# A change to a kernel

A Trainium2 kernel in raw Bass. Each change is traced through the code before it is run; then its result is given, and at the end why.

## The inputs

From the reference program:

~~~python
kernel_name = 'mk_xattn_ffn_d1_seqx_r4_a8d2b6'
~~~

The reference program's inputs, by name, type and shape:

~~~text
x: float32 [16, 256, 256]
ctx_1024: float32 [16, 77, 256]
L0_xattn_w_q: float32 [256, 256]
L0_xattn_b_q: float32 [256]
L0_xattn_w_k: float32 [256, 256]
L0_xattn_b_k: float32 [256]
L0_xattn_w_v: float32 [256, 256]
L0_xattn_b_v: float32 [256]
L0_xattn_w_o: float32 [256, 256]
L0_xattn_b_o: float32 [256]
L0_ffn_router_w: float32 [256, 8]
L0_ffn_gate_w: float32 [8, 256, 1024]
L0_ffn_up_w: float32 [8, 256, 1024]
L0_ffn_down_w: float32 [8, 1024, 256]
~~~

## The kernel

This version passes the check below. Parts that the changes do not touch are left out, as marked.

~~~python
from contextlib import ExitStack
import numpy as np
import concourse.bass as bass
from concourse import mybir
from concourse.alu_op_type import AluOpType as ALU
F32 = mybir.dt.float32
F16 = mybir.dt.float16
I32 = mybir.dt.int32
U32 = mybir.dt.uint32
ACT = mybir.ActivationFunctionType
AX = mybir.AxisListType
P = 128
B, S, D = 16, 256, 256
KS = 77
H, DK = 16, 16
E, F = 8, 1024
T = B * S
KC = D // P
NT = S // P
FC = F // P
HG = 4
UNITS = NT * H // HG
VW = DK + 1
EPS = 1e-5
WS = 32.0
S_SCALE = 1.0 / (WS * WS * 4.0)
H_DOWN = 1.0 / 256.0
TS = 256
TILE = P
LEAST = 4
PAD = LEAST * TILE
TILES = 2 * T // TILE + LEAST * E
REGION = T + PAD
RW = D + E + 1
WCOLS = 3 * KC * F
PIECE = 512
PIECES = WCOLS // PIECE
EARLY_AT = (2, 6)
FIRST_WEIGHTS = (1, 2, 0)
PIECES_AT = (0, 3, 6, 9, 12)
PREPARING = 2
LOADING = 2
AHEAD = 3
HELD_FROM = 11
STEPS = 2
FS = FC // STEPS
RSQRT_SEED = 0x5F3759DF
LN_STEPS = 1 + 3 + 9 + 1
LOW_ON_ACT = (0, 1, 2, 3, 4, 5, 6)
ROUTE = 3
STAGES = 6
SCATTER = NT * 16
CHUNKS = 12
HEADS = P // DK
SPREAD = HEADS * 16
BY_SP = 5
class At:
    def __init__(self, plus, reg=None, times=0):
        self.plus, self.reg, self.times = plus, reg, times
    def __add__(self, n):
        return At(self.plus + n, self.reg, self.times)
    def __sub__(self, n):
        return self + (-n)
    def value(self, per, k=0):
        n = per * self.plus + k
        return n if self.reg is None else self.reg * (per * self.times) + n
def after(eng, sem, value):
    if not isinstance(value, int) or value > 0:
        eng.wait_ge(sem, value)
def apart(eng, passed):
    eng.sem_inc(passed, 1)
def build(nc, x, ctx_t, w_q, b_q, w_k, b_k, w_v, b_v, w_o, b_o, router_w, gate_w, up_w, down_w, out):
    rows_dram = nc.dram_tensor("expert_rows", (E * REGION, RW), F32, kind="Internal").ap()
    x_tiles = x.rearrange("(b t p) d -> b p t d", t=NT, p=P)
    out_tiles = out[0:T, :].rearrange("(b t p) d -> b p t d", t=NT, p=P)
    with ExitStack() as stack:
        def sb(name, shape, dt=F32):
            return stack.enter_context(nc.sbuf_tensor(name, shape, dt))
        def bank(name):
            return stack.enter_context(nc.psum_tensor(name, [P, 512], F32))
        def sem(name):
            return stack.enter_context(nc.semaphore(name))
        ident = sb("ident", [P, P])
        ident16 = sb("ident16", [P, P], F16)
        before = sb("before", [P, P], F16)
# ... lines 86 to 103 left out
        bv32 = sb("bv32", [KS, D])
# ... lines 105 to 121 left out
        cx_hi = sb("cx_hi", [P, KC, KS], F16)
        cx_lo = sb("cx_lo", [P, KC, KS], F16)
        k_full = sb("k_full", [P, KC, KS])
        v_full = sb("v_full", [KS, D])
# ... lines 126 to 178 left out
        ps_att, ps_a, ps_r, ps_c = banks[4:8]
# ... lines 180 to 185 left out
        ps_y = banks[4]
        ps_xt = ps_a[:, 0:KC * TILE].bitcast(F16).rearrange("p (c l s) -> p c l s", c=KC, l=2)
        passed = sem("passed")
        w_in = [sem(f"w_in{n}") for n in range(4)]
# ... lines 190 to 192 left out
        w_hi_ready = sem("w_hi_ready")
        w_lo_ready = sem("w_lo_ready")
        bias_ready = sem("bias_ready")
        const_base = sem("const_base")
# ... lines 197 to 204 left out
        q_made = sem("q_made")
        q_hi_ready = sem("q_hi_ready")
        q_lo_ready = sem("q_lo_ready")
        cx_hi_ready = sem("cx_hi_ready")
        cx_lo_ready = sem("cx_lo_ready")
        kv_made = sem("kv_made")
        kv_full = sem("kv_full")
        k_part = sem("k_part")
        v_part = sem("v_part")
        kd_ready = sem("kd_ready")
        kd_clear = sem("kd_clear")
        zero_set = sem("zero_set")
        s_made = sem("s_made")
        max_ready = sem("max_ready")
        shifted = sem("shifted")
        exp_ready = sem("exp_ready")
        p_turned = sem("p_turned")
        pt_hi_ready = sem("pt_hi_ready")
        p_rest = sem("p_rest")
        lo_by_act = sem("lo_by_act")
        lo_by_dve = sem("lo_by_dve")
        pv_made = sem("pv_made")
        inv_ready = sem("inv_ready")
        att_ready = sem("att_ready")
        at_turned = sem("at_turned")
# ... lines 230 to 280 left out
        def load_expert(eng, e):
            for m, w in enumerate((gate_w, up_w)):
                eng.dma_start(e_stage[:, m * KC * F:(m + 1) * KC * F].rearrange("p (c f) -> p c f", c=KC),
                              w[bass.ds(e, 1), :, :].rearrange("a (c p) f -> p (a c) f", p=P)).then_inc(e_in, 16)
            eng.dma_start(e_stage[:, 2 * KC * F:].rearrange("p (c d) -> p c d", c=FC),
                          down_w[bass.ds(e, 1), :, :].rearrange("a (c p) d -> p (a c) d", p=P)).then_inc(e_in, 16)
        def chunk_of_second(eng, n):
            m, k = divmod(n, CHUNKS // 3)
            cols = slice(n * PIECE, (n + 1) * PIECE)
            if m < 2:
                c, half = divmod(k, 2)
                eng.dma_start(e_stage[:, cols], (gate_w, up_w)[m][1, c * P:(c + 1) * P, half * PIECE:(half + 1) * PIECE]).then_inc(e1_in, 16)
            else:
                rows_of = PIECE // D * P
                eng.dma_start(e_stage[:, cols].rearrange("p (c d) -> p c d", d=D),
                              down_w[1, k * rows_of:(k + 1) * rows_of, :].rearrange("(c p) d -> p c d", p=P)).then_inc(e1_in, 16)
        def landed(eng, j, plus=0):
            for half in scattered:
                after(eng, half, j.value(SCATTER, plus))
        def rows_at(j):
            return 2 if j.reg is None and j.plus == B - 1 else j.plus % 2
        def spread_key(eng, par, h):
            own = slice(h * DK, (h + 1) * DK)
            eng.dma_start(k_diag[own, par, :, :, h, :], k_parts[own]).then_inc(kd_ready, 16)
        def batches(eng, body, last_rounds):
            for first in range(STAGES):
                body(*[At(first - stage) if first >= stage else None for stage in range(STAGES)])
            with eng.Fori(0, (B - STAGES) // 2) as k:
                for odd in range(2):
                    body(*[At(STAGES + odd - stage, k, 2) for stage in range(STAGES)])
            for first in range(B, B + 2):
                body(*[At(first - stage) if first - stage < B else None for stage in range(STAGES)])
            last_rounds(At(B - 1), At(B - 2), At(B - 3))
        def early_pieces(n):
            first, end = EARLY_AT
            per = PIECES // (end - first)
            if n and n.reg is None and first <= n.plus < end:
                return range((n.plus - first) * per, (n.plus - first + 1) * per)
            return ()
        def is_first(j):
            return bool(j) and j.reg is None and j.plus == 0
        def ps_x(j):
            return ps_c if is_first(j) else ps_a
        def unit(c, b, a, u):
            at, v = (c, u + UNITS) if u < 0 else (b, u) if u < UNITS else (a, u - UNITS)
            return (at, v) if at else None
        def low_done(eng, i, u):
            back, v = divmod(u, UNITS)
            on_act = v in LOW_ON_ACT
            done = [w for w in range(v + 1) if (w in LOW_ON_ACT) == on_act]
            per = len(LOW_ON_ACT) if on_act else UNITS - len(LOW_ON_ACT)
            after(eng, lo_by_act if on_act else lo_by_dve, i.value(per, per * back + len(done)))
        def of_act(u):
            return len([w for w in LOW_ON_ACT if w <= u])
        def pieces_at(j, s):
            n = j * STEPS + s
            return range(PIECES_AT[n], PIECES_AT[n + 1])
        def tile_count(eng, e):
            least = LEAST if e else AHEAD + LOADING
            return eng.value_load(tiles_i[0:1, e:e + 1], min_val=least, max_val=T // TILE)
        @block.sync
        def _(sp):
            weights = (w_q, w_k, w_v, w_o)
            def load_weight(n):
                sp.dma_start(w_stage[:, n, :, :], weights[n].rearrange("(c p) e -> p c e", p=P)).then_inc(w_in[n], 16)
# ... lines 346 to 350 left out
            sp.dma_start(bk[:], b_k).then_inc(r_in, 16)
            sp.dma_start(bv[:], b_v.partition_broadcast(KS)).then_inc(r_in, 16)
            sp.dma_start(bo[:], b_o.partition_broadcast(1)).then_inc(r_in, 16)
            sp.dma_start(r_stage[:], router_w.rearrange("(c p) e -> p c e", p=P)).then_inc(r_in, 16)
            load_weight(3)
            sp.dma_start(xres[:], x_tiles[0]).then_inc(xres_in, 16)
            def load_a(j):
                after(sp, xn_ready, j.value(NT))
                sp.dma_start(xin[:], x_tiles[bass.ds(j.value(1), 1)].rearrange("a p t d -> p (a t) d")).then_inc(x_in, 16)
                after(sp, cx_lo_ready, j.value(1))
                sp.dma_start(cx[:], ctx_t[bass.ds(j.value(1), 1)].rearrange("a (c p) k -> p (a c) k", p=P)).then_inc(cx_in, 16)
            def store_c(j):
                after(sp, x2_ready, j.value(1, 1))
                sp.dma_start(out_tiles[bass.ds(j.value(1), 1)].rearrange("a p t d -> p (a t) d"), x2[:]).then_inc(x2_out, 16)
            def load_c(j):
                after(sp, x2_ready, j.value(1))
                sp.dma_start(xres[:], x_tiles[bass.ds(j.value(1), 1)].rearrange("a p t d -> p (a t) d")).then_inc(xres_in, 16)
            def spread_keys(j, heads=range(HEADS)):
                after(sp, k_part, j.value(2, 2))
                apart(sp, passed)
                after(sp, s_made, j.value(UNITS, -UNITS))
                apart(sp, passed)
                for h in heads:
                    spread_key(sp, j.plus % 2, h)
            def round_of(j):
                load_a(j)
                spread_keys(j - 1)
                store_c(j - 3)
                load_c(j - 2)
# ... lines 380 to 390 left out
            def load_second(chunks):
                for n in chunks:
                    after(sp, e1_in, 16 * n)
                    chunk_of_second(sp, n)
            def load_rows(g):
                after(sp, raw_free, g)
                sp.dma_start(raw[:], rows_dram[g * TILE:(g + 1) * TILE, :]).then_inc(raw_in, 16)
# ... lines 398 to 412 left out
            def pad_expert(e):
                at = sp.value_load(pad_i[0:1, e:e + 1], min_val=0, max_val=E * REGION - PAD)
                sp.dma_start(rows_dram[bass.ds(at, PAD), :].rearrange("(s p) w -> p s w", p=P),
                             pads[:]).then_inc(pad_out, 16)
# ... lines 417 to 444 left out
        def _(pe):
            def three(dst, a_hi, a_lo, b_hi, b_lo, chunks, ends=True):
                for c in range(chunks):
                    pe.matmul(dst, a_hi(c), b_hi(c), start=c == 0, stop=False)
                    pe.matmul(dst, a_hi(c), b_lo(c), start=False, stop=False)
                    mm = pe.matmul(dst, a_lo(c), b_hi(c), start=False, stop=ends and c == chunks - 1)
                return mm
            def first_use(j, sem, value):
                if j.reg is None and j.plus == 0:
                    pe.wait_ge(sem, value)
            def turn_x(j):
                after(pe, xn_ready, j.value(NT, NT))
                if not is_first(j):
                    after(pe, kv_full, j.value(KC + 1, KC + 1))
                for t in range(NT):
                    for c in range(KC):
                        mm = pe.transpose(ps_x(j)[:, c * S + t * P:c * S + (t + 1) * P], xn[:, t, c * P:(c + 1) * P], ident[:])
                mm.then_inc(xt_turned, 1)
            def project_kv(j):
                after(pe, cx_lo_ready, j.value(1, 1))
                after(pe, q_lo_ready, j.value(KC))
                after(pe, kv_full, j.value(KC + 1))
                first_use(j, w_lo_ready, 2)
                for m in range(KC):
                    three(ps_a[:, m * KS:(m + 1) * KS],
                          lambda c: w_hi[:, 1, c, m * P:(m + 1) * P], lambda c: w_lo[:, 1, c, m * P:(m + 1) * P],
                          lambda c: cx_hi[:, c, :], lambda c: cx_lo[:, c, :], KC)
                three(ps_a[0:KS, KC * KS:KC * KS + D], lambda c: cx_hi[:, c, :], lambda c: cx_lo[:, c, :],
                      lambda c: w_hi[:, 2, c, :], lambda c: w_lo[:, 2, c, :], KC).then_inc(kv_made, 1)
            def project_q(j):
                after(pe, xt_lo_ready, j.value(1, 1))
                first_use(j, w_lo_ready, 3)
                for m in range(KC):
                    mm = three(ps_x(j)[:, m * S:(m + 1) * S],
                               lambda c: w_hi[:, 0, c, m * P:(m + 1) * P], lambda c: w_lo[:, 0, c, m * P:(m + 1) * P],
                               lambda c: xt_hi[:, c, :], lambda c: xt_lo[:, c, :], KC)
                mm.then_inc(q_made, 1)
            def score(i, par, u):
                t, v = divmod(u, UNITS // NT)
                m, half = divmod(v, 2)
                if u == 0:
                    after(pe, q_lo_ready, i.value(KC, KC))
                    after(pe, kd_ready, i.value(SPREAD, SPREAD))
                after(pe, shifted, i.value(UNITS, u - 1))
                keys = [k_diag[:, par, l, m, half * HG:(half + 1) * HG, :].rearrange("p h k -> p (h k)") for l in range(2)]
                three(ps_score[u % 2][:, 0:HG * KS],
                      lambda c: q_hi[:, par, m, t * P:(t + 1) * P], lambda c: q_lo[:, par, m, t * P:(t + 1) * P],
                      lambda c: keys[0], lambda c: keys[1], 1).then_inc(s_made, 1)
            def turn_probs(i, u):
                after(pe, exp_ready, i.value(UNITS, u + 1))
                low_done(pe, i, u - 2)
                for h in range(HG):
                    mm = pe.matmul(ps_probs[u % 2][0:KS, h * P:(h + 1) * P], probs[:, u % 2, h, :], ident[:], is_transpose=True,
                                   start=h == 0, stop=h == HG - 1)
                mm.then_inc(p_turned, 1)
            def take_high(i, u):
                after(pe, pt_hi_ready, i.value(UNITS, u + 1))
                pe.matmul(ps_probs[u % 2][0:KS, :], minus16[0:KS, 0:KS], pt_hi[:, u % 2, :],
                          start=False, stop=True, skip_group_check=True).then_inc(p_rest, 1)
            def weigh_values(i, par, u):
# ... lines 505 to 510 left out
                for g in range(HG):
                    h = v * HG + g
                    mm = three(ps_att[:, h * VW:(h + 1) * VW],
                               lambda c: pt_hi[:, u % 2, g * P:(g + 1) * P], lambda c: pt_lo[:, u % 2, g * P:(g + 1) * P],
                               lambda c: v_parts[:, par, 0, h, :], lambda c: v_parts[:, par, 1, h, :], 1)
                mm.then_inc(pv_made, 1)
            def turn_att(j):
                after(pe, att_ready, j.value(NT, NT))
                after(pe, x2_ready, j.value(1))
                for t in range(NT):
                    for c in range(KC):
                        mm = pe.transpose(ps_c[:, c * S + t * P:c * S + (t + 1) * P], att[:, t, c * P:(c + 1) * P], ident[:])
                mm.then_inc(at_turned, 1)
            def project_o(j):
                after(pe, at_lo_ready, j.value(1, 1))
                first_use(j, w_lo_ready, 4)
                first_use(j, bo_ready, 5)
                for t in range(NT):
                    mm = three(ps_c[:, t * D:(t + 1) * D],
                               lambda c: at_hi[:, c, t * P:(t + 1) * P], lambda c: at_lo[:, c, t * P:(t + 1) * P],
                               lambda c: w_hi[:, 3, c, :], lambda c: w_lo[:, 3, c, :], KC, False)
                    mm = pe.matmul(ps_c[:, t * D:(t + 1) * D], row_ones[:], bo_parts[:], start=False, stop=True)
                mm.then_inc(o_made, 1)
            def turn_x2(r, par):
                after(pe, row_ready, r.value(2, 2))
                after(pe, slots_ready, r.value(1))
                parts = rows[:, par, :, 0:D].bitcast(F16)
                for c in range(KC):
                    for l in range(2):
                        for t in range(NT):
                            mm = pe.transpose(ps_x2t[:, c, l, t * P:(t + 1) * P],
                                              parts[:, t, l * D + c * P:l * D + (c + 1) * P], ident16[:])
                mm.then_inc(x2_turned, 1)
            def router(r):
                after(pe, x2t_ready, r.value(1, 1))
                first_use(r, w_lo_ready, 5)
                for t in range(NT):
                    mm = three(ps_logits[:, t, :],
                               lambda c: x2t[:, c, 0, t * P:(t + 1) * P], lambda c: x2t[:, c, 1, t * P:(t + 1) * P],
                               lambda c: r_hi[:, c, :], lambda c: r_lo[:, c, :], KC)
                mm.then_inc(logits_made, 1)
            def ranks(r):
                after(pe, both_ready, r.value(1, 1))
                pe.matmul(ps_ranks[0], before[:], both16[:, 0, :], start=True, stop=True)
                pe.matmul(ps_ranks[1], before[:], both16[:, 1, :], start=True, stop=False)
                pe.matmul(ps_ranks[1], ones16[:], both16[:, 0, :], start=False, stop=True)
                pe.matmul(ps_ranks[2], ones16[:], both16[:, 0, :], start=True, stop=False)
                pe.matmul(ps_ranks[2], ones16[:], both16[:, 1, :], start=False, stop=True).then_inc(ranks_made, 1)
            pe.wait_ge(const_ready, 9)
            def body(n, a, b, c, r, z):
                extra = {0: [(z, ranks)],
                         1: [(not is_first(a) and a, turn_x), (c, turn_att)],
                         2: [(a, project_q)],
                         6: [(is_first(n) and n, turn_x)],
                         3: [(c, project_o)],
                         4: [(r, lambda r: turn_x2(r, r.plus % 2))],
                         5: [(r, router)],
                         7: [(n, project_kv)]}
                for u in range(UNITS):
                    if at := unit(c, b, a, u + 2):
                        score(at[0], at[0].plus % 2, at[1])
                    if (at := unit(c, b, a, u - 1)) and at[1] in LOW_ON_ACT:
                        take_high(*at)
                    if at := unit(c, b, a, u - 2):
                        weigh_values(at[0], at[0].plus % 2, at[1])
                    if b:
                        turn_probs(b, u)
                    for at, stage in extra.get(u, []):
                        if at:
                            stage(at)
            def turn_rows(g):
                pe.wait_ge(raw_in, g * 16 + 16)
                parts = raw[:, 0:D].bitcast(F16)
                for c in range(KC):
                    for l in range(2):
                        mm = pe.transpose(ps_xt[:, c, l, :], parts[:, l * D + c * P:l * D + (c + 1) * P], ident16[:])
                mm.then_inc(xg_turned, 1)
            def gate_up(g, parity, s, part=range(FS)):
                if s == 0 and part[0] == 0:
                    pe.wait_ge(xg_ready, g + 1)
                for k in part:
                    f = s * FS + k
                    for m, dst in ((0, ps_gate[s]), (1, ps_up[s])):
                        at = lambda c: m * KC * F + c * F + f * P
                        mm = three(dst[:, k * TILE:(k + 1) * TILE],
                                   lambda c: e_hi[:, parity, at(c):at(c) + P], lambda c: e_lo[:, parity, at(c):at(c) + P],
                                   lambda c: xg[:, c, 0, :], lambda c: xg[:, c, 1, :], KC)
                if part[-1] == FS - 1:
                    mm.then_inc(gu_made, 1)
            def down(g, parity, s, back=0, part=range(FS)):
                pe.wait_ge(h_lo_ready, g * STEPS + (s + 1 - back * STEPS))
                if s == 0 and part[0] == 0:
                    after(pe, y_ready, g)
                for k in part:
                    f = s * FS + k
                    at = 2 * KC * F + f * D
                    pe.matmul(ps_y[:, 0:D], h_hi[:, f, :], e_hi[:, parity, at:at + D], start=f == 0, stop=False)
                    pe.matmul(ps_y[:, 0:D], h_hi[:, f, :], e_lo[:, parity, at:at + D], start=False, stop=False)
                    mm = pe.matmul(ps_y[:, 0:D], h_lo[:, f, :], e_hi[:, parity, at:at + D], start=False, stop=f == FC - 1)
                if s == STEPS - 1 and part[-1] == FS - 1:
                    mm.then_inc(y_made, 1)
            def tile(g, parity, parity_before, follows, goes_on):
                gate_up(g, parity, 0)
                if follows:
                    down(g, parity_before, 1, 1)
                if goes_on:
                    turn_rows(g + 1)
                gate_up(g, parity, 1)
                down(g, parity, 0)
# ... lines 620 to 674 left out
        def _(act):
            def split_weight(n):
                act.wait_ge(w_in[n], 16)
                act.activation(w_hi[:, n, :, :], w_stage[:, n, :, :], ACT.Copy, scale=WS).then_inc(w_hi_ready, 1)
            def split_later():
                split_weight(3)
                act.wait_ge(r_in, 80)
                act.activation(r_hi[:], r_stage[:], ACT.Copy, scale=WS).then_inc(w_hi_ready, 1)
                act.wait_ge(bias_ready, 6)
            def clear_keys(par):
                act.wait_ge(zero_set, 1)
                act.activation(k_diag[:, par].rearrange("p l c h k -> p (l c h k)"),
                               zero[:].broadcast_to([P, 2 * KC * HEADS * KS]), ACT.Copy).then_inc(kd_clear, 1)
            def spread_half():
                act.wait_ge(kd_clear, 1)
                act.wait_ge(k_part, 2)
                for h in range(BY_SP, HEADS):
                    spread_key(act, 0, h)
# ... lines 693 to 695 left out
            def split_x(j):
                after(act, xt_turned, j.value(1, 1))
                after(act, q_made, j.value(1))
                act.activation(xt_hi[:].rearrange("p c s -> p (c s)"), ps_x(j)[:], ACT.Copy).then_inc(xt_hi_ready, 1)
            def split_q(j, par):
                after(act, q_made, j.value(1, 1))
                after(act, s_made, j.value(UNITS, -UNITS))
                for m in range(KC):
                    act.activation(q_hi[:, par, m, :], ps_x(j)[:, m * S:(m + 1) * S], ACT.Identity,
                                   bias=bq32[:, m:m + 1]).then_inc(q_hi_ready, 1)
            def exponentials(i, u):
                after(act, shifted, i.value(UNITS, u + 1))
                act.activation(probs[:, u % 2, :, :], probs[:, u % 2, :, :], ACT.Exp, scale=S_SCALE).then_inc(exp_ready, 1)
            def split_probs(i, u):
                after(act, p_turned, i.value(UNITS, u + 1))
                after(act, pv_made, i.value(UNITS, u - 1))
                act.activation(pt_hi[:, u % 2, :], ps_probs[u % 2][0:KS, :], ACT.Copy).then_inc(pt_hi_ready, 1)
            def split_att(j):
                after(act, at_turned, j.value(1, 1))
                after(act, o_made, j.value(1))
                act.activation(at_hi[:].rearrange("p c s -> p (c s)"), ps_c[:], ACT.Copy).then_inc(at_hi_ready, 1)
            def copy_x2(r):
                after(act, x2_turned, r.value(1, 1))
                act.activation(x2t[:].rearrange("p c l s -> p (c l s)"), ps_x2t[:].rearrange("p c l s -> p (c l s)"),
                               ACT.Copy).then_inc(x2t_ready, 1)
            def split_weights(e, parity, n):
                cols = slice(n * PIECE, (n + 1) * PIECE)
                act.activation(e_hi[:, parity, cols], e_stage[:, cols], ACT.Copy, scale=WS).then_inc(e_hi_ready, 1)
            def router_exp(r):
                after(act, shift_ready, r.value(1, 1))
                act.activation(expl[:], expl[:], ACT.Exp, scale=1.0 / WS).then_inc(expl_ready, 1)
            def low_probs(i, u):
                after(act, p_rest, i.value(len(LOW_ON_ACT), of_act(u)))
                act.activation(pt_lo[:, u % 2, :], ps_probs[u % 2][0:KS, :], ACT.Copy).then_inc(lo_by_act, 1)
            def norm(j, which, src, dst, used, per, ready, m):
                after(act, ln, m.value(LN_STEPS, LN_STEPS))
                after(act, used, j.value(per))
                for t in range(NT):
                    at = which * NT + t
                    act.activation(dst[:, t, :], src[:, t, :], ACT.Identity, bias=ln_bias[:, at:at + 1],
                                   scale=ln_rstd[:, at:at + 1]).then_inc(ready, 1)
# ... lines 737 to 758 left out
            def silu(g, s):
                act.wait_ge(gu_made, g * STEPS + (s + 1))
                act.activation(g_act[:, s, :], ps_gate[s][:], ACT.Silu, scale=1.0 / WS).then_inc(silu_ready, 1)
            def high_h(g, s):
                act.wait_ge(h_ready, g * STEPS + (s + 1))
                act.activation(h_hi[:, s * FS:(s + 1) * FS, :].rearrange("p f t -> p (f t)"), h_full[:, s, :],
                               ACT.Copy).then_inc(h_hi_ready, 1)
            def silu_step(g, s):
                silu(g, s)
                high_h(g, s)
            def fetch(k, function):
                after(act, seeded, k)
                act.activation(seed[:], ident[0:1, 0:1], function).then_inc(seeded, 1)
# ... lines 772 to 796 left out
            for e in range(E):
                n = tile_count(act, e)
                prepare = LOADING + PREPARING if e + 1 < E else 0
                for j in range(0 if e else AHEAD, prepare):
                    if e and j == LOADING:
                        act.wait_ge(e_in, 48 * (e + 1))
                    for s in range(STEPS):
                        silu_step(j if e == 0 else act.snap(first + j), s)
                        if j >= LOADING:
                            for piece in pieces_at(j - LOADING, s):
# ... lines 807 to 816 left out
        def _(dve):
            def twos(ap):
                return ap.unsqueeze(2)
            def low_weight(k, n):
                dve.wait_ge(w_hi_ready, k)
                dve.scalar_tensor_tensor(w_lo[:, n, :, :].rearrange("p c e -> p (c e)"),
                                         w_stage[:, n, :, :].rearrange("p c e -> p (c e)"), WS,
                                         w_hi[:, n, :, :].rearrange("p c e -> p (c e)"), ALU.mult, ALU.subtract).then_inc(w_lo_ready, 1)
            def prepare():
                dve.memset(ln_mv[:], 0.0).then_inc(bias_ready, 1)
                dve.memset(bo_parts[:], 0.0).then_inc(bo_ready, 1)
                dve.memset(row_ones[:], WS).then_inc(bo_ready, 1)
                dve.wait_ge(bias_ready, 1)
            def prepare_first(n0):
                for k, n in enumerate(FIRST_WEIGHTS):
                    low_weight(k + 1, n)
                low_x(n0)
                dve.wait_ge(const_ready, 9)
                dve.tensor_copy(expert_f[:], expert_i[:]).then_inc(bias_ready, 1)
                dve.tensor_copy(next_row[:], region_i[:]).then_inc(bias_ready, 1)
                dve.wait_ge(r_in, 80)
                for full, scaled in ((bq, bq32), (bk, bk32), (bv, bv32)):
                    dve.tensor_scalar(scaled[:], full[:], WS, None, ALU.mult).then_inc(bias_ready, 1)
                dve.tensor_scalar(bo_wide[:], bo[:], WS, None, ALU.mult).then_inc(bo_ready, 1)
                dve.wait_ge(bias_ready, 6)
            def prepare_later():
                dve.wait_ge(bo_ready, 3)
                dve.tensor_copy(bo_parts[0:1, :], bo_wide[:]).then_inc(bo_ready, 1)
                dve.wait_ge(bo_ready, 4)
                dve.tensor_tensor(bo_parts[2 * DK:2 * DK + 1, :], bo_wide[:], bo_parts[0:1, :], ALU.subtract).then_inc(bo_ready, 1)
                low_weight(4, 3)
                dve.wait_ge(w_hi_ready, 5)
                dve.scalar_tensor_tensor(r_lo[:], r_stage[:], WS, r_hi[:], ALU.mult, ALU.subtract).then_inc(w_lo_ready, 1)
            def sum_x(j, which, src, come, per, ready):
                after(dve, come, j.value(per, per))
                for t in range(NT):
                    ins = dve.bn_stats(ln_stats[:, which * NT + t, :], src[:, t, :])
                ins.then_inc(ready, 1)
            def statistics(m, n, c):
                cols = slice(0 if n else NT, 2 * NT if c else NT)
                var, tmp, rstd, bias, mv = ln_var[:, cols], ln_tmp[:, cols], ln_rstd[:, cols], ln_bias[:, cols], ln_mv[:, cols, :]
                done = 0
                def step(ins):
                    nonlocal done
                    ins.then_inc(ln, 1)
                    done += 1
                def settle():
                    after(dve, ln, m.value(LN_STEPS, done))
# ... lines 865 to 873 left out
                settle()
                step(dve.tensor_scalar(var, mv[:, :, 1], EPS, None, ALU.add))
                yield
                settle()
# ... lines 878 to 882 left out
                if c:
                    after(dve, x2n_ready, c.value(NT))
                step(dve.tensor_scalar(rstd.bitcast(I32), tmp.bitcast(I32), -1.0, float(RSQRT_SEED), ALU.mult, ALU.add))
                for _ in range(3):
                    yield
# ... lines 888 to 891 left out
                    step(dve.scalar_tensor_tensor(tmp, tmp, -0.5, var, ALU.mult, ALU.mult))
                    yield
                    settle()
                    step(dve.scalar_tensor_tensor(rstd, tmp, 1.5, rstd, ALU.add, ALU.mult))
                yield
                settle()
                step(dve.scalar_tensor_tensor(bias, mv[:, :, 0], -1.0, rstd, ALU.mult, ALU.mult))
                assert done == LN_STEPS
            def low_x(j):
                after(dve, xt_hi_ready, j.value(1, 1))
                dve.tensor_tensor(xt_lo[:].rearrange("p c s -> p (c s)"), ps_x(j)[:], xt_hi[:].rearrange("p c s -> p (c s)"),
                                  ALU.subtract).then_inc(xt_lo_ready, 1)
            def full_kv(j):
                after(dve, kv_made, j.value(1, 1))
                after(dve, k_part, j.value(2))
                after(dve, v_part, j.value(2))
                for m in range(KC):
                    dve.tensor_scalar(k_full[:, m, :], ps_a[:, m * KS:(m + 1) * KS], bk32[:, m:m + 1], None,
                                      ALU.add).then_inc(kv_full, 1)
                dve.tensor_tensor(v_full[:], ps_a[0:KS, KC * KS:KC * KS + D], bv32[:], ALU.add).then_inc(kv_full, 1)
            def high_rows(r, par):
                after(dve, x2n_ready, r.value(NT, NT))
                if par < 2:
                    landed(dve, r, -SCATTER)
                dve.tensor_copy(rows[:, par, :, 0:D].bitcast(F16)[:, :, 0:D], x2n[:]).then_inc(row_hi_ready, 1)
            def low_q(j, par):
                after(dve, q_hi_ready, j.value(KC, KC))
                for m in range(KC):
                    dve.scalar_tensor_tensor(q_lo[:, par, m, :], ps_x(j)[:, m * S:(m + 1) * S], bq32[:, m:m + 1],
                                             q_hi[:, par, m, :], ALU.add, ALU.subtract).then_inc(q_lo_ready, 1)
            def scores(u):
                return ps_score[u % 2][:, 0:HG * KS].rearrange("p (h k) -> p h k", h=HG)
            def maximum(i, u):
                after(dve, s_made, i.value(UNITS, u + 1))
                dve.tensor_reduce(row_max[:, u % 2, :], scores(u), AX.X, ALU.max).then_inc(max_ready, 1)
            def shift(i, u):
                after(dve, max_ready, i.value(UNITS, u + 1))
                after(dve, p_turned, i.value(UNITS, u - 1))
                dve.tensor_tensor(probs[:, u % 2, :, :], scores(u), twos(row_max[:, u % 2, :]).broadcast_to([P, HG, KS]),
                                  ALU.subtract).then_inc(shifted, 1)
            def low_probs(i, u):
                after(dve, pt_hi_ready, i.value(UNITS, u + 1))
                dve.tensor_tensor(pt_lo[:, u % 2, :], ps_probs[u % 2][0:KS, :], pt_hi[:, u % 2, :],
                                  ALU.subtract).then_inc(lo_by_dve, 1)
            def normalize(i, t):
                heads = ps_att[:, 0:H * VW].rearrange("p (h w) -> p h w", h=H)
                after(dve, pv_made, i.value(UNITS, (t + 1) * UNITS // NT))
                dve.reciprocal(inv_sum[:], heads[:, :, DK]).then_inc(inv_ready, 1)
                after(dve, inv_ready, i.value(NT, t + 1))
                after(dve, at_turned, i.value(1))
                dve.tensor_tensor(att[:, t, :].rearrange("p (h w) -> p h w", h=H), heads[:, :, 0:DK],
                                  twos(inv_sum[:]).broadcast_to([P, H, DK]), ALU.mult).then_inc(att_ready, 1)
            def low_att(j):
                after(dve, at_hi_ready, j.value(1, 1))
                dve.tensor_tensor(at_lo[:].rearrange("p c s -> p (c s)"), ps_c[:], at_hi[:].rearrange("p c s -> p (c s)"),
                                  ALU.subtract).then_inc(at_lo_ready, 1)
            def residual(j):
                after(dve, o_made, j.value(1, 1))
                after(dve, xres_in, j.value(16, 16))
                after(dve, x2_out, j.value(16))
                after(dve, x2n_ready, j.value(NT))
                dve.scalar_tensor_tensor(x2[:].rearrange("p t d -> p (t d)"), ps_c[:], 1.0 / (WS * WS),
                                         xres[:].rearrange("p t d -> p (t d)"), ALU.mult, ALU.add).then_inc(x2_ready, 1)
            def wide(ap):
                return ap.unsqueeze(2).broadcast_to([P, NT, E])
            def route_top(r):
                done = 0
                def step(ins):
                    nonlocal done
                    ins.then_inc(route, 1)
                    done += 1
                def settle():
                    after(dve, route, r.value(ROUTE, done))
# ... lines 965 to 981 left out
                settle()
                dve.tensor_tensor(both16[:], pick[:, :, 0, :], pick[:, :, 1, :], ALU.add).then_inc(both_ready, 1)
            def combine_weights(r, par):
                after(dve, expl_ready, r.value(1, 1))
                done = 0
                def step(ins):
                    nonlocal done
                    ins.then_inc(route_w, 1)
                    done += 1
# ... lines 991 to 1008 left out
                def step(ins):
                    nonlocal done
                    ins.then_inc(route_s, 1)
                    done += 1
                def settle():
                    after(dve, route_s, r.value(4, done))
# ... lines 1015 to 1027 left out
            def low_weights(e, parity, n):
                cols = slice(n * PIECE, (n + 1) * PIECE)
                dve.wait_ge(e_hi_ready, e * PIECES + (n + 1))
                dve.scalar_tensor_tensor(e_lo[:, parity, cols], e_stage[:, cols], WS, e_hi[:, parity, cols],
                                         ALU.mult, ALU.subtract).then_inc(e_lo_ready, 1)
# ... lines 1033 to 1035 left out
                def between():
                    for chain in under_way:
                        next(chain, None)
                def finish(chain):
                    for _ in chain:
                        pass
                def start(chain):
                    under_way.append(chain)
# ... lines 1044 to 1102 left out
            def make_tables():
                dve.wait_ge(slots_ready, B)
                done = 0
                def step(ins):
                    nonlocal done
                    ins.then_inc(counted, 1)
                    done += 1
                    dve.wait_ge(counted, done)
# ... lines 1111 to 1116 left out
                dve.tensor_copy(pad_i[:], next_row[0:1, :]).then_inc(tables_ready, 1)
                dve.tensor_scalar(rest_i[:], tiles_f[:, E - 1:E], -1.0, None, ALU.add).then_inc(tables_ready, 1)
            def take_rows(g):
                dve.wait_ge(xg_turned, g + 1)
                after(dve, gu_made, g * STEPS)
                dve.tensor_copy(xg[:], ps_xt).then_inc(xg_ready, 1)
                after(dve, tail_kept, g)
                dve.tensor_copy(tail_in[:], raw[:, D:RW]).then_inc(raw_free, 1)
            def keep_tail(g):
                dve.wait_ge(raw_free, g + 1)
                after(dve, meta_ready, g * 2)
                dve.tensor_copy(tail[:], tail_in[:]).then_inc(tail_kept, 1)
            def finish(g, e):
                dve.wait_ge(added, g * 16)
                dve.wait_ge(tail_kept, g)
                dve.tensor_copy(tok_row[:], tail[:, E:E + 1].bitcast(U32)).then_inc(meta_ready, 1)
                dve.tensor_copy(w_row[:], tail[:, e:e + 1]).then_inc(meta_ready, 1)
                dve.wait_ge(meta_ready, g * 2)
                dve.wait_ge(y_made, g)
                dve.tensor_scalar(y_sb[:], ps_y[:, 0:D], w_row[:], 8.0 / WS, ALU.mult, ALU.mult).then_inc(y_ready, 1)
            def combine(g, s):
                dve.wait_ge(silu_ready, g * STEPS + (s + 1))
                dve.scalar_tensor_tensor(h_full[:, s, :], ps_up[s][:], H_DOWN, g_act[:, s, :],
                                         ALU.mult, ALU.mult).then_inc(h_ready, 1)
            def low_h(g, s):
                dve.wait_ge(h_hi_ready, g * STEPS + (s + 1))
                dve.tensor_tensor(h_lo[:, s * FS:(s + 1) * FS, :].rearrange("p f t -> p (f t)"), h_full[:, s, :],
                                  h_hi[:, s * FS:(s + 1) * FS, :].rearrange("p f t -> p (f t)"), ALU.subtract).then_inc(h_lo_ready, 1)
# ... lines 1145 to 1159 left out
                def run(*chains):
                    left = list(chains)
                    while left:
                        left = [chain for chain in left if next(chain, False) is None]
# ... lines 1164 to 1230 left out
        def _(pool):
# ... lines 1232 to 1254 left out
            def write_pads():
                pool.wait_ge(const_ready, 9)
                pool.wait_ge(ones_set, 4)
                pool.dma_start(rows_dram[0:AHEAD * TILE, :].rearrange("(s p) w -> p s w", p=P), pads[:, 0:AHEAD, :]).then_inc(pad_ahead, 16)
                pool.dma_start(out[T:T + TS, :].rearrange("(s p) d -> p s d", p=P), pads[:, 0:TS // P, 0:D]).then_inc(added, 16)
            def split_expert(pieces):
                pool.wait_ge(e_in, 48)
                for n in pieces:
                    cols = slice(n * PIECE, (n + 1) * PIECE)
                    pool.tensor_scalar(e_stage[:, cols], e_stage[:, cols], WS, None, ALU.mult).then_inc(e_scaled, 1)
                    pool.wait_ge(e_scaled, n + 1)
                    pool.tensor_copy(e_hi[:, 0, cols], e_stage[:, cols]).then_inc(e_hi_ready, 1)
                    pool.wait_ge(e_hi_ready, n + 1)
                    pool.tensor_tensor(e_lo[:, 0, cols], e_stage[:, cols], e_hi[:, 0, cols], ALU.subtract).then_inc(e_lo_ready, 1)
            def split_cx(j):
                after(pool, cx_in, j.value(16, 16))
                after(pool, kv_made, j.value(1))
                apart(pool, passed)
                pool.tensor_copy(cx_hi[:], cx[:]).then_inc(cx_hi_ready, 1)
                after(pool, cx_hi_ready, j.value(1, 1))
                pool.tensor_tensor(cx_lo[:], cx[:], cx_hi[:], ALU.subtract).then_inc(cx_lo_ready, 1)
            def split_kv(j, par):
                after(pool, kv_full, j.value(KC + 1, KC + 1))
                after(pool, kd_ready, j.value(SPREAD))
                apart(pool, passed)
                pool.tensor_copy(k_parts[:, 0, :, :], k_full[:]).then_inc(k_part, 1)
                after(pool, k_part, j.value(2, 1))
                pool.tensor_tensor(k_parts[:, 1, :, :], k_full[:], k_parts[:, 0, :, :], ALU.subtract).then_inc(k_part, 1)
                after(pool, pv_made, j.value(UNITS, -UNITS))
                v_heads = v_full[:].rearrange("k (h w) -> k h w", h=H)
                apart(pool, passed)
                pool.tensor_copy(v_parts[:, par, 0, :, 0:DK], v_heads).then_inc(v_part, 1)
                after(pool, v_part, j.value(2, 1))
                pool.tensor_tensor(v_parts[:, par, 1, :, 0:DK], v_heads, v_parts[:, par, 0, :, 0:DK], ALU.subtract).then_inc(v_part, 1)
            def make_rows(j, par):
                if par < 2:
                    landed(pool, j, -SCATTER)
                parts = rows[:, par, :, 0:D].bitcast(F16)
                apart(pool, passed)
                pool.tensor_copy(rows[:, par, :, RW - 1].bitcast(I32), token_i[:]).then_inc(row_ready, 1)
                after(pool, row_hi_ready, j.value(1, 1))
                after(pool, row_ready, j.value(2, 1))
                pool.tensor_tensor(parts[:, :, D:2 * D], x2n[:], parts[:, :, 0:D], ALU.subtract).then_inc(row_ready, 1)
                pool.tensor_scalar(token_i[:], token_i[:], float(S), None, ALU.add).then_inc(token_ready, 1)
                after(pool, token_ready, j.value(1, 1))
            def scatter(r, par, apart_by, part=range(2 * NT)):
                if r.reg is None and r.plus == 0:
                    pool.wait_ge(pad_ahead, 16)
                after(pool, row_ready, r.value(2, 2))
# ... lines 1304 to 1314 left out
            def body(n, a, b, c, r, z):
# ... lines 1316 to 1326 left out
                if pieces := early_pieces(n):
                    split_expert(pieces)
            def add(g):
                pool.wait_ge(added, g * 16 + 16)
                pool.wait_ge(y_ready, g + 1)
                apart(pool, passed)
                pool.indirect_dma_start(out, bass.IndirectOffsetOnAxis(tok_row[:], 0),
                                        y_sb[:], None, compute_op=ALU.add).then_inc(added, 16)
            def last_rounds(c, r, z):
                make_rows(r, rows_at(r))
                scatter(z, rows_at(z), 2)
                scatter(r, rows_at(r), 2, range(0, 1))
                make_rows(c, rows_at(c))
                scatter(r, rows_at(r), 2, range(1, 4))
                pool.wait_ge(x2_out, 16 * B)
                add(0)
                scatter(c, rows_at(c), 0)
# ... lines 1344 to 1350 left out
def kernel(**inputs):
# ... lines 1352 to 1368 left out
    args = [nc.dram_tensor(n, a.shape, mybir.dt.from_np(a.dtype), kind="ExternalInput").ap() for n, a in arrays.items()]
    args.append(nc.dram_tensor("out_0", (T + TS, D), F32, kind="ExternalOutput").ap())
# ... lines 1371 to 1374 left out
~~~

## The check

Each version is built for the chip and then run in the instruction-level simulator with its race detector on. The run must end, and the outputs must be finite and agree with the reference within bounds. A version can fail by a data race, a semaphore race, a deadlock, NaN or inf, wrong values, a read of memory that it has not written, or a refusal by the build. The simulator fills memory that was never written with NaN and refuses most reads of bytes that still belong to an earlier tile.

## Change 1, to the kernel above

~~~diff
--- before.py
+++ after.py
@@ -53,7 +53,7 @@
 CHUNKS = 12
 HEADS = P // DK
 SPREAD = HEADS * 16
-BY_SP = 5
+BY_SP = 4
 class At:
     def __init__(self, plus, reg=None, times=0):
         self.plus, self.reg, self.times = plus, reg, times
@@ -214,6 +214,7 @@
         kd_ready = sem("kd_ready")
         kd_clear = sem("kd_clear")
         zero_set = sem("zero_set")
+        k_first = sem("k_first")
         s_made = sem("s_made")
         max_ready = sem("max_ready")
         shifted = sem("shifted")
@@ -460,15 +461,19 @@
                     for c in range(KC):
                         mm = pe.transpose(ps_x(j)[:, c * S + t * P:c * S + (t + 1) * P], xn[:, t, c * P:(c + 1) * P], ident[:])
                 mm.then_inc(xt_turned, 1)
-            def project_kv(j):
+            def project_k(j):
                 after(pe, cx_lo_ready, j.value(1, 1))
                 after(pe, q_lo_ready, j.value(KC))
                 after(pe, kv_full, j.value(KC + 1))
-                first_use(j, w_lo_ready, 2)
+                first_use(j, w_lo_ready, 1)
                 for m in range(KC):
-                    three(ps_a[:, m * KS:(m + 1) * KS],
+                    mm = three(ps_a[:, m * KS:(m + 1) * KS],
                           lambda c: w_hi[:, 1, c, m * P:(m + 1) * P], lambda c: w_lo[:, 1, c, m * P:(m + 1) * P],
                           lambda c: cx_hi[:, c, :], lambda c: cx_lo[:, c, :], KC)
+                if is_first(j):
+                    mm.then_inc(k_first, 1)
+            def project_v(j):
+                first_use(j, w_lo_ready, 2)
                 three(ps_a[0:KS, KC * KS:KC * KS + D], lambda c: cx_hi[:, c, :], lambda c: cx_lo[:, c, :],
                       lambda c: w_hi[:, 2, c, :], lambda c: w_lo[:, 2, c, :], KC).then_inc(kv_made, 1)
             def project_q(j):
@@ -561,11 +566,10 @@
                 extra = {0: [(z, ranks)],
                          1: [(not is_first(a) and a, turn_x), (c, turn_att)],
                          2: [(a, project_q)],
-                         6: [(is_first(n) and n, turn_x)],
                          3: [(c, project_o)],
                          4: [(r, lambda r: turn_x2(r, r.plus % 2))],
                          5: [(r, router)],
-                         7: [(n, project_kv)]}
+                         7: [(n, project_k), (is_first(n) and n, turn_x), (n, project_v)]}
                 for u in range(UNITS):
                     if at := unit(c, b, a, u + 2):
                         score(at[0], at[0].plus % 2, at[1])
@@ -830,7 +834,6 @@
             def prepare_first(n0):
                 for k, n in enumerate(FIRST_WEIGHTS):
                     low_weight(k + 1, n)
-                low_x(n0)
                 dve.wait_ge(const_ready, 9)
                 dve.tensor_copy(expert_f[:], expert_i[:]).then_inc(bias_ready, 1)
                 dve.tensor_copy(next_row[:], region_i[:]).then_inc(bias_ready, 1)
@@ -839,6 +842,8 @@
                     dve.tensor_scalar(scaled[:], full[:], WS, None, ALU.mult).then_inc(bias_ready, 1)
                 dve.tensor_scalar(bo_wide[:], bo[:], WS, None, ALU.mult).then_inc(bo_ready, 1)
                 dve.wait_ge(bias_ready, 6)
+                full_k(n0)
+                low_x(n0)
             def prepare_later():
                 dve.wait_ge(bo_ready, 3)
                 dve.tensor_copy(bo_parts[0:1, :], bo_wide[:]).then_inc(bo_ready, 1)
@@ -901,13 +906,18 @@
                 after(dve, xt_hi_ready, j.value(1, 1))
                 dve.tensor_tensor(xt_lo[:].rearrange("p c s -> p (c s)"), ps_x(j)[:], xt_hi[:].rearrange("p c s -> p (c s)"),
                                   ALU.subtract).then_inc(xt_lo_ready, 1)
-            def full_kv(j):
-                after(dve, kv_made, j.value(1, 1))
+            def full_k(j):
+                if is_first(j):
+                    dve.wait_ge(k_first, 1)
                 after(dve, k_part, j.value(2))
-                after(dve, v_part, j.value(2))
                 for m in range(KC):
                     dve.tensor_scalar(k_full[:, m, :], ps_a[:, m * KS:(m + 1) * KS], bk32[:, m:m + 1], None,
                                       ALU.add).then_inc(kv_full, 1)
+            def full_kv(j):
+                after(dve, kv_made, j.value(1, 1))
+                if not is_first(j):
+                    full_k(j)
+                after(dve, v_part, j.value(2))
                 dve.tensor_tensor(v_full[:], ps_a[0:KS, KC * KS:KC * KS + D], bv32[:], ALU.add).then_inc(kv_full, 1)
             def high_rows(r, par):
                 after(dve, x2n_ready, r.value(NT, NT))
@@ -1274,12 +1284,14 @@
                 after(pool, cx_hi_ready, j.value(1, 1))
                 pool.tensor_tensor(cx_lo[:], cx[:], cx_hi[:], ALU.subtract).then_inc(cx_lo_ready, 1)
             def split_kv(j, par):
-                after(pool, kv_full, j.value(KC + 1, KC + 1))
+                after(pool, kv_full, j.value(KC + 1, KC if is_first(j) else KC + 1))
                 after(pool, kd_ready, j.value(SPREAD))
                 apart(pool, passed)
                 pool.tensor_copy(k_parts[:, 0, :, :], k_full[:]).then_inc(k_part, 1)
                 after(pool, k_part, j.value(2, 1))
                 pool.tensor_tensor(k_parts[:, 1, :, :], k_full[:], k_parts[:, 0, :, :], ALU.subtract).then_inc(k_part, 1)
+                if is_first(j):
+                    pool.wait_ge(kv_full, KC + 1)
                 after(pool, pv_made, j.value(UNITS, -UNITS))
                 v_heads = v_full[:].rearrange("k (h w) -> k h w", h=H)
                 apart(pool, passed)
~~~

### Trace

1. The diff, hunk by hunk.
   - `BY_SP` goes 5 to 4: the split of the first `k_diag` spread between SP and ACT, on `kd_ready`.
   - A new semaphore `k_first`.
   - `project_kv` becomes `project_k` (ps_a columns 0:154, `w_lo_ready` 1, `k_first` for j=0) and `project_v` (ps_a columns 154:410, `w_lo_ready` 2, `kv_made`).
   - `extra`: for the first batch, turn_x moves from unit 6 to unit 7, between the two projections. It writes ps_c.
   - DVE: `low_x(n0)` moves behind the bias work, and `full_k(n0)` is put in front of it.
   - `full_kv` is split. `full_k` writes k_full; the V half writes v_full; both use `kv_full`.
   - Pool `split_kv`: for j=0 the K half waits for `kv_full` 2, the V half for 3.

2. BY_SP. HEADS = 128/16 = 8, SPREAD = 128. ACT's `for h in range(BY_SP, HEADS)` now does heads 4 to 7, 64 increments. If SP's share for batch 0 is range(BY_SP), heads 0 to 3 add 64, total 128, which `after(pe, kd_ready, i.value(SPREAD, SPREAD))` wants. SP's first call is in left out lines; the constant governs both sides as far as printed. ACT writes partitions 64:128 after `kd_clear` 1 and `k_part` 2. Nothing fails in the printed part.

3. Weights for the early start. FIRST_WEIGHTS = (1, 2, 0), and `low_weight(k + 1, n)` raises `w_lo_ready` to 1 with w_lo[1], to 2 with w_lo[2], to 3 with w_lo[0]. project_k reads slot 1 after 1, project_v slot 2 after 2, project_q slot 0 after 3. low_weight(1, 1) waits `w_hi_ready` 1; ACT's order of splits is partly left out but the old code read it by the same k. cx_hi and cx_lo are covered by `cx_lo_ready` 1. These operands are written before use.

4. Does `three` give the handle used for `k_first`? It returns mm, the last matmul for m=1. The Trainium skill states that matmuls complete in program order, so `k_first` = 1 means both K groups have finished. Only PE increments it, once; DVE waits once. The increment and wait match.

5. Could the new order hang? PE in round 0, unit 7: project_k(0), turn_x(0), project_v(0). DVE: three low weights, constants, bias work to `bias_ready` 1+2+3 = 6, full_k waits `k_first`, then low_x waits `xt_hi_ready` 1. project_k needs only `w_lo_ready` 1 and Pool's cx split. turn_x(0) needs `xn_ready` 2; since the old DVE stream also waited in low_x(n0) inside prepare_first, the statistics for x0 have to stand before it. ACT's split_x(0) follows `xt_turned` 1. In the old order k_part came after low_x, so ACT could only stand at spread_half after its split_x(0). No cycle appears.

6. Counts of `kv_full`. Batch 0: full_k raises it to 2, full_kv(0) waits `kv_made` 1, skips full_k and raises it to 3. Pool's K half waits 2, its V half 3. Batch 1: kv_made 2, full_k (k_part 2, a wait that frees k_full), `kv_full` 5, then v_part 2, then 6. Pool's `j.value(3, 3)` = 6, and turn_x(1) wants 6. Middle batch 7: 21 to 24; batch 15: 45 to 48. All agree. The v_full overwrite still waits v_part 2j, k_full still waits k_part 2j.

7. Bias bytes. full_k(0) reads bk32 after `dve.wait_ge(bias_ready, 6)`, and the third scaled bias is the sixth increment. Closed.

8. PSUM accumulation bits. project_v starts with start=True in ps_a's bank and clears bits on quadrants that K also used. The K groups are complete and need no further accumulation, and a clear leaves the data. No wrong sum.

9. Who touches ps_a while project_v writes it? ps_a is one [P, 512] fp32 bank. The new lines on DVE are `dve.wait_ge(k_first, 1)` and then `dve.tensor_scalar(k_full[:, m, :], ps_a[:, m * KS:(m + 1) * KS], ...)`, reading columns 0:77 and 77:154 on all 128 partitions. PE, after `k_first`, goes on to turn_x(0), then `three(ps_a[0:KS, KC * KS:KC * KS + D], ...)`, columns 154:410 on partitions 0:77. The columns are disjoint, but bank and quadrants 0 to 2 are shared. The Trainium skill states that a TensorE write and a VectorE read of one bank and quadrant at once raise PSUM_COLLISION even at disjoint columns.

10. Does anything order the two? project_v's own wait is only `first_use(j, w_lo_ready, 2)`, reached by low_weight(2, 2), which DVE issues before full_k. turn_x(0) waits `xn_ready` 2, and its `kv_full` wait is skipped: `if not is_first(j)`. Could xn_ready carry the order? ACT's norm waits `ln` and use of xn; the statistics precede prepare_first by step 5, so they do not follow full_k. turn_x(0) writes ps_c and no wait holds PE until `kv_full` 2. The transposes merely take time. DVE for its part may still stand at `r_in` 80 when `k_first` arrives, so its two reads can fall right across project_v's six matmuls. In the old code `kv_made` followed the V group, so DVE read ps_a only after PE was finished with it. Suspicion stands.

11. Later batches. full_kv(j) waits `kv_made` j+1 before full_k(j), so the reads follow project_v(j). turn_x(j) waits `kv_full`. The unordered pair exists for batch 0 only. ps_c: ACT split_x(0) and DVE low_x(0) stay ordered by xt_hi_ready, and turn_att(0) comes rounds later. No second conflict.

12. Weighing. Counts, operands and progress close. What remains is PE's project_v(0) write against DVE's full_k(0) read in ps_a's bank, with no semaphore path either way. It is met in the first round, before any output. Its bytes are disjoint, so values would probably survive, and the forecast is a race report for a PSUM bank conflict. The residual doubt is whether the accesses are judged by bank and by ordering rather than by actual timing.

Verdict before the run: it fails with a data race (chance of passing: 13 in 100).

### Result

The version failed with a data race.

~~~text
PsumBankConflict: PSUM bank conflict (core 0): DVE READ(bank5) and the earlier PE WRITE(bank5) both use PSUM bank 5, partitions 0-31, and nothing orders them: the earlier instruction is PE instruction #22 and engine DVE is only synchronized with PE instructions through #12.
Prior Instruction I-693 :  PE Matmult out=[dt.float32@bank5_set+154:[[512, 77], [1, 256]]] in=[dt.float16@w_hi_set+1280:[[2048, 128], [1, 256]], dt.float16@cx_lo_set+77:[[154, 128], [1, 77]]] start_tensor_calc=False stop_tensor_calc=True tile_size=(128, 128) tile_position=(0, 0)  update:S[kv_made]++1
Current Instruction I-7611 : DVE TensorScalarPtr wait:S[k_first]>=1 out=[dt.float32@k_full_set:[[154, 128], [1, 77]]] in=[dt.float32@bank5_set:[[512, 128], [1, 77]], dt.float32@bk32_set:[[2, 128], [1, 1]]] op0=AluOpType.add reverse0=False op1=AluOpType.bypass reverse1=False apply_transpose=False is_tensor_scalar_addr=False is_scalar_tensor_tensor=False is_tensor_tensor_scan=False negate_second_output=False  update:S[kv_full]++1
~~~

## Trying a fix

Steps 9 and 10 hold: PE #22, project_v(0)'s last matmul at bank5 column 154, meets full_k(0)'s read of bank5, while `k_first` covers PE only through #12. A repair must hold project_v(0) until `kv_full` reaches KC; a DVE wait for `kv_made` would undo the early K half.

~~~diff
--- before.py
+++ after.py
@@ -475,4 +475,5 @@
             def project_v(j):
                 first_use(j, w_lo_ready, 2)
+                first_use(j, kv_full, KC)
                 three(ps_a[0:KS, KC * KS:KC * KS + D], lambda c: cx_hi[:, c, :], lambda c: cx_lo[:, c, :],
                       lambda c: w_hi[:, 2, c, :], lambda c: w_lo[:, 2, c, :], KC).then_inc(kv_made, 1)
~~~

Both DVE reads raise `kv_full`, so a PE wait for 2 puts all six V matmuls behind them. The third increment follows `kv_made`, so it cannot satisfy this wait. No cycle shows: full_k(0) needs only `k_first`, the biases and earlier DVE work, and turn_x(0) still precedes the wait. Later batches keep their order through `kv_made`. A second fault could lie in the left-out start of SP, ACT or DVE, or in the moved `low_x`. Chance of passing: 88 in 100.

The patched version passed the check.

The pass confirms that the wait closes the conflict without a deadlock; the patched version was not run on a chip. It cures the fault and keeps the early K half. It gives up the overlap of V(0)'s matmuls with DVE's K reads, and PE now stands behind the bias work. "A repair must hold project_v(0)" is too strong: V(0)'s result in a separate free bank, written and read there, would also do.

## Why change 1 failed

The Trainium skill's rule on PSUM decides the case: a TensorE write and a VectorE read of one bank and quadrant must be kept apart, even at disjoint columns. Before the change, `kv_made` on V's last matmul held both reads back. On a chip an overlap in time raises error status 1004, and the reads mostly return wrong data. Chip behaviour: not run.

The trace in hindsight. The forecast was right. Steps 9 and 10 decided it, and both hold. One remark in step 12 is too weak: "Its bytes are disjoint, so values would probably survive" can hold for the simulator at most, since colliding reads on a chip mostly return wrong data even at disjoint columns. Step 2 rested on a left-out SP line for heads 0 to 3 ("If SP's share for batch 0"), and step 5 inferred the place of the x0 statistics; the patched version keeps both arrangements, and its pass supports them. The closing doubt, whether accesses are judged by bank and by ordering, is settled by the message's "nothing orders them". The trace named no second fault, and the run of the patched version showed none.

To carry over. When a semaphore is added so that a reader can start on part of a PSUM bank early, check whether another engine can still read or write that bank in the same quadrants, at any columns, with no wait that orders its access and the early read.
